# A change to a kernel

A Trainium2 kernel in raw Bass. Each change is traced through the code before it is run; then its result is given, and at the end why.

## The inputs

The reference program's inputs, by name, type and shape:

~~~text
L0_attn_hidden_states: float32 [4, 512, 1024]
L0_attn_Wq: float32 [1024, 1024]
L0_attn_Wk: float32 [1024, 1024]
L0_attn_Wv: float32 [1024, 1024]
L0_attn_Wo: float32 [1024, 1024]
L0_ffn_weight: float32 [1024, 1024]
L0_ffn_bias: float32 [1024]
L0_ffn_gate_w: float32 [8, 1024]
L0_ffn_in_channel_scale: float32 [8, 1024]
L0_ffn_out_channel_scale: float32 [8, 1024]
~~~

## The kernel

This version passes the check below. Parts that the changes do not touch are left out, as marked.

~~~python
from contextlib import ExitStack
import concourse.bass as bass
from concourse import mybir
F32 = mybir.dt.float32
F32R = mybir.dt.float32r
BF16 = mybir.dt.bfloat16
ALU = mybir.AluOpType
ACT = mybir.ActivationFunctionType
AX = mybir.AxisListType
P = 128
BATCH, SEQ, EMBED = 4, 512, 1024
KT = EMBED // P
QT = SEQ // P
# ... lines 14 to 18 left out
STEPS = 2 * 2 * PAIRS
MASK = -1.0e9 / 8.0
PHI, PLO = 0, 1
# ... lines 22 to 26 left out
def raw(ap):
    return ap.bitcast(F32)
def split_matmuls(pe, out, hi_lo_stationary, hi_lo_moving, first=True, final=True):
    (sh, sl), (mh, ml) = hi_lo_stationary, hi_lo_moving
# ... lines 31 to 46 stand in the diff
        moments = sb("ff_moments", [P, 2, 2], F32)
        ln = sb("ff_ln", [P, 7, 2], F32)
        logit_t = sb("ff_logit_t", [2 * EXPERTS, SEQ], F32)
        parts = sb("ff_parts", [P, QT, 2 * EXPERTS], F32)
        route = sb("ff_route", [P, QT, EXPERTS], F32)
        route_e = sb("ff_route_e", [P, QT, EXPERTS], F32)
# ... lines 53 to 60 stand in the diff
        z = keep["z"]
        w_rows = keep["w_stage"]
        w_sign = out_sc[:].rearrange("p a b -> p (a b)").bitcast(BF16).rearrange("p (a n) -> p a n", a=2)
        gate_rows = xs_full[0:EXPERTS, :, :].rearrange("p a b -> p (a b)")
        chan_rows = z
        tr_ps = psum("ff_tr", [P, 2, 4, P])
        small_ps = psum("ff_small", [P, SEQ])
# ... lines 68 to 79 stand in the diff
        gate_mm, gate_sb, gate_tr = sem("ff_gate_mm"), sem("ff_gate_sb"), sem("ff_gate_tr")
        shifted, expd, route_ok, route_tr, route_sb = (sem("ff_shifted"), sem("ff_expd"), sem("ff_route_ok"),
# ... lines 82 to 90 stand in the diff
                slot = X_SLOT[n]
# ... lines 92 to 104 stand in the diff
                sp.dma_start(xn_store[j, :, 1, :, :], raw(xn[j][PLO][:])).then_inc(xn_out[j], 16)
            def store_z(n):
                sp.wait_ge(z_add, n + 1)
                sp.dma_start(z_store[n * P:(n + 1) * P, :], z[:, n % 2, :]).then_inc(z_out[n % 2], 16)
# ... lines 109 to 143 stand in the diff
                sp.wait_ge(xn_out[i], 32)
        @block.tensor
        def _(pe):
# ... lines 147 to 153 stand in the diff
            def gate_w_transposes():
                pe.wait_ge(gate_in, 16)
                for k in range(KT):
                    last = pe.transpose(gate_ps[:, k, :], gate_rows[:, k * P:(k + 1) * P], keep["ident"][0:EXPERTS, 0:EXPERTS])
                last.then_inc(gate_w_tr, 1)
# ... lines 159 to 170 stand in the diff
                hi, lo = xn[j % 2]
                pe.wait_ge(x_lo, 8 * (j + 1))
# ... lines 173 to 178 left out
            def gate_transposes(j):
                pe.wait_ge(gate_sb, 2 * j + 1)
                for t in range(QT):
                    last = pe.transpose(small_ps[:, 16 * t:16 * t + 16], logit_t[:, t * P:(t + 1) * P],
                                        keep["ident"][0:2 * EXPERTS, 0:2 * EXPERTS])
                last.then_inc(gate_tr, 1)
# ... lines 185 to 189 left out
            def in_scale(j, k):
                if k == 0:
                    pe.wait_ge(route_sb, j + 1)
                    pe.wait_ge(x_lo, 8 * (j + 1))
                if k >= 2:
                    pe.wait_ge(scaled, KT * j + k - 1)
                pe.matmul(tr_ps[:, k % 2, :, :], keep["chan_in"][:, k * P:(k + 1) * P], route_t[:, j % 2, :],
                          start=True, stop=True).then_inc(sc_mm, 1)
            def ffn(n, ks):
                j, t = divmod(n, QT)
                tok = slice(t * P, (t + 1) * P)
                for k in ks:
                    if k == 0 and n >= 2:
                        pe.wait_ge(z_mul, n - 1)
                    if k % 4 == 0:
                        h = k // 4
                        if 2 * n + h >= 1:
                            pe.wait_ge(osc_sb, 2 * n + h)
                        pe.matmul(osc_ps[:], route_t[:, j % 2, tok], keep["chan_out"][:, h * HALF:(h + 1) * HALF],
                                  start=True, stop=True).then_inc(osc_mm, 1)
                    if t == 0:
                        pe.wait_ge(xs_l, KT * j + k + 1)
                    for part in (xs_hi, xs_lo):
                        for o in range(2):
                            last = pe.matmul(z_ps[n % 2][:, o, :], part[:, k, tok],
                                             keep["sign_t"][:, k, o * HALF:(o + 1) * HALF],
# ... lines 216 to 218 left out
                if ks[-1] == KT - 1:
                    last.then_inc(z_mm, 1)
            pe.wait_ge(ident_copies, 2)
            sign_transposes(0)
            x_transposes(0)
# ... lines 224 to 247 stand in the diff
                for k in range(4):
                    in_scale(j, k + 4)
                    ffn(QT * j, (k,))
                ffn(QT * j, range(4, 7))
                if more:
                    x_transposes(m)
                ffn(QT * j, range(7, KT))
                ffn(QT * j + 1, range(4))
                if more:
                    x_transposes(m + 1)
# ... lines 258 to 267 left out
                if more:
                    gate_transposes(j + 1)
                ffn(QT * j + 2, range(6, KT))
                ffn(QT * j + 3, range(4))
                if more:
                    route_transposes(j + 1)
                for k in range(4, KT):
                    ffn(QT * j + 3, (k,))
                    if more:
                        in_scale(j + 1, k - 4)
# ... lines 278 to 287 stand in the diff
            def chan_high(c):
                act.wait_ge(chan_in_sem, 8 * 16)
                act.activation(keep[("chan_in", "chan_out")[c]][:], chan_rows[:, c, :], ACT.Copy).then_inc(chan_hi, 1)
            def ln_root(n):
                act.wait_ge(ln_var, n // 2 + 1)
                act.activation(ln[:, 1, :], ln[:, 0, :], ACT.Sqrt).then_inc(ln_sqrt, 1)
            def x_high(n):
                j, t = divmod(n, QT)
                tok = slice(t * P, (t + 1) * P)
                if j >= 2 and t == 0:
                    act.wait_ge(xn_out[j % 2], 32)
                    act.wait_ge(gate_mm, j - 1)
# ... lines 300 to 309 stand in the diff
            def parts_copy(j):
                act.wait_ge(gate_tr, j + 1)
                act.activation(parts[:].rearrange("p t e -> p (t e)"), small_ps[:, 0:QT * 2 * EXPERTS], ACT.Copy).then_inc(gate_sb, 1)
                act.wait_ge(shifted, j + 1)
                act.activation(route_e[:], route[:], ACT.Exp).then_inc(expd, 1)
            def route_copy(j):
                act.wait_ge(route_tr, j + 1)
                act.activation(route_t[:, j % 2, :], small_ps[:], ACT.Copy).then_inc(route_sb, 1)
            def xs_high(j, ks):
                for k in ks:
                    act.wait_ge(scaled, KT * j + k + 1)
                    if j >= 1:
                        if k < KT - 1:
                            act.wait_ge(xs_free, (KT - 1) * (j - 1) + k + 1)
                        else:
                            act.wait_ge(z_mm, QT * j)
                    act.activation(xs_hi[:, k, :], xs_full[:, k % 2, :], ACT.Copy).then_inc(xs_h, 1)
            def out_scale(n, h):
                act.wait_ge(osc_mm, 2 * n + h + 1)
                if n >= 1 and h == 0:
                    act.wait_ge(z_mul, n)
# ... lines 331 to 355 stand in the diff
                n = QT * j
                m = n + QT
# ... lines 358 to 363 stand in the diff
                if more:
                    ln_root(m + 2)
                    x_high(m + 1)
                out_scale(n + 1, 1)
                if more:
                    x_high(m + 2)
                out_scale(n + 2, 0)
                if more:
                    x_high(m + 3)
                if m + 4 < BATCH * QT:
# ... lines 374 to 383 left out
                if more:
                    xs_high(j + 1, range(4))
        @block.vector
        def _(dve):
            chain = [0]
            def then(ins):
                chain[0] += 1
                ins.then_inc(ln_a, 1)
# ... lines 392 to 409 stand in the diff
                    dve.wait_ge(x_in[slot], 16 * X_SLOT[:n + t + 1].count(slot))
                    for h in range(2):
                        last = dve.bn_stats(stats[:, t, h, :], x_tile[n + t][:, h * HALF:(h + 1) * HALF])
                then(last)
                for t in range(2):
                    last = dve.bn_aggr(moments[:, t, :], stats[:, t, :, :])
                then(last)
                dve.tensor_scalar(ln[:, 0, :], moments[:, :, 1], LN_EPS, None, ALU.add).then_inc(ln_var, 1)
                dve.wait_ge(ln_sqrt, n // 2 + 1)
                then(dve.reciprocal(ln[:, 2, :], ln[:, 1, :]))
                then(dve.tensor_tensor(ln[:, 3, :], ln[:, 2, :], ln[:, 2, :], ALU.mult))
                then(dve.tensor_tensor(ln[:, 4, :], ln[:, 3, :], ln[:, 0, :], ALU.mult))
                then(dve.tensor_scalar(ln[:, 5, :], ln[:, 4, :], -0.5, 1.5, ALU.mult, ALU.add))
                then(dve.tensor_tensor(ln[:, 6, :], ln[:, 2, :], ln[:, 5, :], ALU.mult))
                for t in range(2):
                    dve.tensor_scalar(x_tile[n + t], x_tile[n + t], moments[:, t, 0:1], ln[:, 6, t:t + 1],
                                      ALU.subtract, ALU.mult).then_inc(normed, 1)
            def x_low(n):
                j, t = divmod(n, QT)
                tok = slice(t * P, (t + 1) * P)
# ... lines 430 to 436 stand in the diff
                then(dve.tensor_tensor(route[:], parts[:, :, 0:EXPERTS], parts[:, :, EXPERTS:2 * EXPERTS], ALU.add))
                then(dve.tensor_reduce(route_m[:, 0, :], route[:], AX.X, ALU.max))
                dve.tensor_tensor(route[:], route[:], route_m[:, 0, :].unsqueeze(2).to_broadcast([P, QT, EXPERTS]),
                                  ALU.subtract).then_inc(shifted, 1)
# ... lines 441 to 450 left out
                for c in (64, 96):
                    dve.tensor_tensor(route4[:, :, c:c + EXPERTS], route[:], raw(route4[:, :, 0:EXPERTS]),
                                      ALU.subtract).then_inc(route_ok, 1)
            def scale(j, ks):
                for k in ks:
                    dve.wait_ge(sc_mm, KT * j + k + 1)
                    if KT * j + k >= 2:
                        dve.wait_ge(xs_l, KT * j + k - 1)
                    dve.tensor_tensor(xs_full[:, k % 2, :], tr_ps[:, k % 2, :, :].rearrange("p a b -> p (a b)"),
                                      xn_full[:, k, :], ALU.mult).then_inc(scaled, 1)
            def z_scale(n):
                dve.wait_ge(z_mm, n + 1)
                dve.wait_ge(osc_sb, 2 * n + 2)
                if n >= 2:
                    dve.wait_ge(z_out[n % 2], 16 * (n // 2))
                dve.tensor_tensor(z[:, n % 2, :].rearrange("p (a b) -> p a b", a=2), z_ps[n % 2][:], out_sc[:],
                                  ALU.mult).then_inc(z_mul, 1)
            dve.wait_ge(idents, 2)
# ... lines 469 to 494 stand in the diff
                m = n + QT
                scale(j, range(4, KT))
                if more:
                    x_low(m)
                z_scale(n)
                if more:
                    layer_norm(m + 2)
                    x_low(m + 1)
                z_scale(n + 1)
                if more:
                    x_low(m + 2)
                    x_low(m + 3)
                if m + 4 < BATCH * QT:
                    layer_norm(m + 4)
                if more:
                    router(j + 1)
                z_scale(n + 2)
                if more:
                    scale(j + 1, range(4))
                z_scale(n + 3)
        @block.gpsimd
        def _(pool):
            def xs_low(j, ks):
# ... lines 518 to 523 stand in the diff
            pool.memset(keep["ident"][:], 0.0).then_inc(idents, 1)
            pool.wait_ge(idents, 1)
            pool.affine_select(out=keep["ident"][:], in_=keep["ident"][:], compare_op=ALU.not_equal, fill=1.0,
                               base=0, pattern=[[-1, P]], channel_multiplier=1).then_inc(idents, 1)
            pool.memset(chan_rows[:], 0.0).then_inc(chan_zero, 1)
            pool.memset(raw(route4[:]), 0.0).then_inc(route_zero, 1)
            pool.memset(keep["causal"][:], 0.0).then_inc(idents, 1)
# ... lines 531 to 536 stand in the diff
                n = QT * j
                xs_low(j, range(4, KT))
                if j >= 1:
# ... lines 540 to 561 stand in the diff
        rotated = [sb(f"at_rotated{c}", [P, SEQ], F32) for c in range(2)]
        v_t = sb("at_v_t", [P, SEQ], F32)
        qk = sb("at_qk", [P, 2, 6, SEQ], F32R)
# ... lines 565 to 575 left out
        wo_part = [[xn[k // 4][part][:].rearrange("p k n -> p (k n)")[:, (k % 4) * EMBED:(k % 4 + 1) * EMBED]
                    for part in (PHI, PLO)] for k in range(KT)]
        att_raw = rope[:].rearrange("p (a b) n -> p a (b n)", a=2)
        x_tile = keep["z"]
        z_tile = turning[:].rearrange("p a b n -> p a (b n)")
        y_tile = [prob[p][:, 0:EMBED] for p in range(2)]
        proj_ps = [psum(f"at_proj{i}", [P, SEQ]) for i in range(2)]
        score_ps = [psum(f"at_score{i}", [P, SEQ]) for i in range(3)]
        pt_ps = [psum(f"at_pt{i}", [P, SEQ]) for i in range(2)]
# ... lines 585 to 594 stand in the diff
        v_copied, v_tr, v_high, v_ready = sem("at_v_copied"), sem("at_v_tr"), sem("at_v_high"), sem("at_v_ready")
        scored, masked, maxed, expd = sem("at_scored"), sem("at_masked"), sem("at_maxed"), sem("at_expd")
        inverted, normed = sem("at_inverted"), sem("at_normed")
        pt_tr, pt_high, pt_ready = sem("at_pt_tr"), sem("at_pt_high"), sem("at_pt_ready")
        pv_done, half_copied, merged = sem("at_pv_done"), sem("at_half_copied"), sem("at_merged")
        att_out = [sem(f"at_att_out{p}") for p in range(2)]
        wo_in, wo_high = [sem(f"at_wo_in{i}") for i in range(3)], sem("at_wo_high")
        wo_low_pool, wo_low_dve = sem("at_wo_low_pool"), sem("at_wo_low_dve")
        att_in, xz_in = [sem(f"at_att_in{p}") for p in range(2)], [sem(f"at_xz_in{p}") for p in range(2)]
# ... lines 604 to 610 stand in the diff
        WO_ON_DVE = (2, 3, 5, 7)
        TILES = BATCH * QT
# ... lines 613 to 617 left out
        def loop(engine, step):
            step(0, 0, 0)
            step(0, 1, 1)
            with engine.Fori(1, STEPS // 2) as i:
                step(i, 2 * i, 0)
# ... lines 623 to 635 stand in the diff
                sp.dma_start(att_store[a], att_t[parity][:]).then_inc(att_out[parity], 16)
            sp.sem_inc(xn_ok, 2 * PAIRS)
            load_weights(1, 1)
            store(0, 0)
            with sp.Fori(2, PAIRS) as idx:
                load_weights(idx, idx)
                store(2 * idx - 3, 1)
                store(2 * idx - 2, 0)
            load_weights(PAIRS, 0)
            for b in range(2):
                sp.wait_ge(projected, 3 * (2 * PAIRS - 2 + b) + 3)
                for part in (PHI, PLO):
                    sp.dma_start(raw(xn[b][part][:]), xn_store[b, :, part, :, :]).then_inc(xn_in, 16)
                sp.wait_ge(xn_in, 32 * (b + 1))
                sp.sem_inc(xn_ok, 1 if b == 0 else 2 * PAIRS - 1)
# ... lines 651 to 656 left out
            def load_wo(k):
                if k < 3:
                    sp.wait_ge(w_ready[k], 2 * PAIRS)
                else:
                    wait_wo(sp, k - 3)
                sp.dma_start(wo_raw[:, k % 3, :], io["wo"][k * P:(k + 1) * P, :]).then_inc(wo_in[k % 3], 16)
            att_view = att_store.rearrange("(f h b) p n -> f b p h n", f=2, h=PAIRS)
            def load_att(n):
                half, b = divmod(n // QT, 2)
                if n % (TILES // 2) == 0:
                    for p in range(2):
                        sp.wait_ge(att_out[p], 16 * PAIRS * (half + 1))
                if n >= 2:
                    sp.wait_ge(att_split, n - 1)
                tok = slice((n % QT) * P, (n % QT + 1) * P)
# ... lines 672 to 676 left out
            def load_xz(n):
                if n >= 2:
                    sp.wait_ge(y_add, n - 1)
                sp.dma_start(x_tile[:, n % 2, :], io["x"][tile_rows(n), :]).then_inc(xz_in[n % 2], 16)
                sp.dma_start(z_tile[:, n % 2, :], z_store[tile_rows(n), :]).then_inc(xz_in[n % 2], 16)
# ... lines 682 to 689 left out
            for p in range(2):
                sp.wait_ge(keep["z_out"][p], 16 * (TILES // 2))
# ... lines 692 to 709 left out
        def _(pe):
            def project(i, s, b, m, ks=range(KT)):
                bank = (0, 1, 0)[m]
                if ks[0] == 0:
                    if b == 0:
                        pe.wait_ge(w_ready[m], i + 1)
                    if m == 0:
                        pe.wait_ge(xn_ok, s + 1)
# ... lines 718 to 722 left out
                for k in ks:
                    last = split_matmuls(pe, proj_ps[bank][:], (w_hi[m][:, k, :], w_lo[m][:, k, :]), (hi[:, k, :], lo[:, k, :]),
                                         first=(k == 0), final=(k == KT - 1))
                if ks[-1] == KT - 1:
                    last.then_inc(projected, 1)
            def v_transposes(s):
                pe.wait_ge(rot_read, 2 * s + 2)
                pe.wait_ge(v_copied, s + 1)
                for t in range(QT):
                    last = pe.transpose(proj_ps[1][:, t * P:(t + 1) * P], v_t[:, t * P:(t + 1) * P], keep["ident"][:])
                last.then_inc(v_tr, 1)
# ... lines 734 to 739 stand in the diff
                    for t, col in tiles:
                        width = (t + 1) * P
# ... lines 742 to 774 left out
            def step(i, s, b):
# ... lines 776 to 786 left out
                if later(s, 1):
# ... lines 788 to 790 left out
                if later(s, 1):
                    prob_transposes(2 * s - 2, 0, (2,))
                project(i, s, b, 2, range(KT - 3, KT))
# ... lines 794 to 801 stand in the diff
                    if first:
                        wait_wo(pe, k)
                    cols = slice(o * HALF, (o + 1) * HALF)
                    last = split_matmuls(pe, y_ps[p][o][:], (w_hi[p][:, k, :], w_lo[p][:, k, :]),
                                         (wo_part[k][PHI][:, cols], wo_part[k][PLO][:, cols]), first=(k == 0), final=(k == KT - 1))
                if o == 1 and ks[-1] == KT - 1:
# ... lines 808 to 843 left out
        def _(act):
            def weights_high(idx, m):
                act.wait_ge(w_in[m], 16 * idx + 16)
                if not isinstance(idx, int) or idx >= 1:
                    act.wait_ge(projected, 3 * (2 * idx - 1) + m + 1)
                act.activation(w_hi[m][:], w_raw[m], ACT.Copy).then_inc(w_high, 1)
# ... lines 850 to 862 left out
            def v_copy(s):
# ... lines 864 to 866 left out
                act.activation(v_t[:], proj_ps[0][:], ACT.Copy).then_inc(v_copied, 1)
            def v_hi(a, parity):
# ... lines 869 to 871 left out
                act.activation(v_hl[parity][:, :, 0:4:3, :], proj_ps[1][:].rearrange("p (t h d) -> p t h d", t=QT, h=2),
                               ACT.Copy).then_inc(v_high, 1)
# ... lines 874 to 884 left out
            def pt_hi_parts(n, h, uses=(0, 1, 2)):
                for u in uses:
# ... lines 887 to 889 left out
                    act.activation(pt_hi[h][:, 512 * u:512 * u + PT_WIDTH[u]], pt_ps[u % 2][:, 0:PT_WIDTH[u]],
                                   ACT.Copy).then_inc(pt_high, 1)
            def copy_low_half(n, h):
# ... lines 893 to 895 left out
                act.activation(low_half[pair_rows[h], :], out_ps[pair_rows[1 - h], :], ACT.Copy).then_inc(half_copied, 1)
            def wo_hi(k):
                act.wait_ge(wo_in[k % 3], 16 * (k // 3 + 1))
                act.wait_ge(projected, 3 * (STEPS - 1 + k // 4))
                act.activation(wo_part[k][PHI], wo_raw[:, k % 3, :], ACT.Copy).then_inc(wo_high, 1)
            def att_hi(n, p):
# ... lines 902 to 906 left out
                act.activation(w_hi[p][:].rearrange("p k n -> p (k n)"), att_raw[:, p, :], ACT.Copy).then_inc(att_high, 1)
# ... lines 908 to 937 left out
            def next_weights(i, m):
                weights_high(i + 1, m)
            def output_weights(i, m):
# ... lines 941 to 943 left out
                elif m == 1:
                    wo_hi(2)
# ... lines 946 to 953 stand in the diff
                step(i, 2 * i, 0, next_weights)
# ... lines 955 to 980 left out
        def _(dve):
# ... lines 982 to 998 left out
            def v_low(a, parity):
                dve.wait_ge(v_high, a + 1)
                dve.tensor_tensor(v_hl[parity][:, :, 1:3, :], proj_ps[1][:].rearrange("p (t h d) -> p t h d", t=QT, h=2),
                                  raw(v_hl[parity][:, :, 0:4:3, :]), ALU.subtract).then_inc(v_ready, 1)
# ... lines 1003 to 1023 left out
            def pt_low_parts(n, h, uses=(0, 1, 2)):
                for u in uses:
                    dve.wait_ge(pt_high, 3 * n + u + 1)
                    cols = slice(512 * u, 512 * u + PT_WIDTH[u])
                    dve.tensor_tensor(pt_lo[h][:, cols], pt_ps[u % 2][:, 0:PT_WIDTH[u]], raw(pt_hi[h][:, cols]),
                                      ALU.subtract).then_inc(pt_ready, 1)
            def merge(a, n, h, parity):
# ... lines 1031 to 1033 left out
                rows = pair_rows[h]
                dve.tensor_tensor(att_t[parity][rows, :], out_ps[rows, :], low_half[rows, :], ALU.add).then_inc(merged, 1)
            def step(i, s, b):
# ... lines 1037 to 1048 left out
                if later(s, 1):
# ... lines 1050 to 1053 left out
                    normalise(2 * s - 1, 1)
                k_low(s, b)
# ... lines 1056 to 1069 stand in the diff
                dve.wait_ge(wo_high, k + 1)
                dve.tensor_tensor(wo_part[k][PLO], wo_raw[:, k % 3, :], raw(wo_part[k][PHI]), ALU.subtract).then_inc(wo_low_dve, 1)
            def gate(n, p):
                dve.wait_ge(y_mm, n + 1)
                dve.wait_ge(silu_done, n + 1)
                if later(n, 2):
                    dve.wait_ge(y_out[p], 8 * (n - p))
                elif n == 0:
# ... lines 1078 to 1082 left out
                dve.tensor_tensor(y_tile[p], y_tile[p], x_tile[:, p, :], ALU.add).then_inc(y_add, 1)
# ... lines 1084 to 1105 left out
        def _(pool):
            def rotate(s, c):
                pool.wait_ge(rot_read, 2 * s + c + 1)
                pool.tensor_tensor(swapped[c][:], swapped[c][:], rope[:, 2 * c + 1, :], ALU.mult).then_inc(rot_a, 1)
# ... lines 1110 to 1113 left out
            def weights_low(idx, m):
                pool.wait_ge(w_high, 3 * idx + m + 1)
                pool.tensor_tensor(w_lo[m][:], w_raw[m], raw(w_hi[m][:]), ALU.subtract).then_inc(w_ready[m], 1)
            def wo_lo(k):
                pool.wait_ge(wo_high, k + 1)
                pool.tensor_tensor(wo_part[k][PLO], wo_raw[:, k % 3, :], raw(wo_part[k][PHI]), ALU.subtract).then_inc(wo_low_pool, 1)
            def att_lo(n, p):
                pool.wait_ge(att_high, n + 1)
                pool.tensor_tensor(w_lo[p][:].rearrange("p k n -> p (k n)"), att_raw[:, p, :],
                                   raw(w_hi[p][:]).rearrange("p k n -> p (k n)"), ALU.subtract).then_inc(att_split, 1)
            def step(i, s, b, last=False):
# ... lines 1125 to 1127 left out
                elif b == 1:
# ... lines 1129 to 1131 left out
                    wo_lo(1)
                    att_lo(0, 0)
# ... lines 1134 to 1144 stand in the diff
            with pool.Fori(1, STEPS // 2 - 1) as i:
                step(i, 2 * i, 0)
# ... lines 1147 to 1156 left out
def later(count, least):
    return not isinstance(count, int) or count >= least
def build(nc, x, wq, wk, wv, wo, weight, bias, gate_w, in_scale, out_scale, rope, out):
    io = {"x": x.rearrange("b s e -> (b s) e"), "wq": wq, "wk": wk, "wv": wv, "wo": wo, "weight": weight, "bias": bias,
          "gate_w": gate_w, "in_scale": in_scale, "out_scale": out_scale, "rope": rope}
    xn_store = nc.dram_tensor("xn_store", (2, P, 2, KT, SEQ), F32, kind="Internal").ap()
    z_store = nc.dram_tensor("z_store", (BATCH * SEQ, EMBED), F32, kind="Internal").ap()
    att_store = nc.dram_tensor("att_store", (STEPS, P, SEQ), F32, kind="Internal").ap()
# ... lines 1165 to 1177 stand in the diff
                keep["chan_in"] = sb(with_ffn, "chan_in", [P, EMBED], F32R)
# ... lines 1179 to 1186 stand in the diff
    import numpy as np
    inv_freq = (np.float32(1.0) / np.float32(10000.0) ** (np.arange(0, HEAD_DIM, 2, dtype=np.float32) / np.float32(HEAD_DIM))).astype(np.float32)
    angle = (np.arange(SEQ, dtype=np.float32)[None, :] * inv_freq[:, None]).astype(np.float32)
# ... lines 1190 to 1192 left out
def kernel(**inputs):
# ... lines 1194 to 1203 left out
    rope = rope_table()
# ... lines 1205 to 1210 left out
~~~

## The check

Each version is built for the chip and then run in the instruction-level simulator with its race detector on. The run must end, and the outputs must be finite and agree with the reference within bounds. A version can fail by a data race, a semaphore race, a deadlock, NaN or inf, wrong values, a read of memory that it has not written, or a refusal by the build. The simulator fills memory that was never written with NaN and refuses most reads of bytes that still belong to an earlier tile.

## Change 1, to the kernel above

~~~diff
--- before.py
+++ after.py
@@ -31,16 +31,15 @@
     pe.matmul(out, sh, mh, start=first, stop=False)
     pe.matmul(out, sh, ml, start=False, stop=False)
     return pe.matmul(out, sl, mh, start=False, stop=final)
-def ffn_block(nc, io, keep, xn, xn_store, z_store):
+def ffn_block(nc, block, io, keep, xn, xn_store, z_store):
     with ExitStack() as ctx:
         def sb(name, shape, dt):
             return ctx.enter_context(nc.sbuf_tensor(name, shape, dt))
         def psum(name, shape, dt=F32):
             return ctx.enter_context(nc.psum_tensor(name, shape, dt))
-        def sem(name):
-            return ctx.enter_context(nc.semaphore(name))
-        x_tiles = sb("ff_x", [P, 3, EMBED], F32)
-        X_SLOT = (0, 1, 2, 0, 1, 2, 3, 4, 0, 5, 1, 2, 0, 3, 4, 5)
+        sem = keep["sem"]
+        x_tiles, xn_full, xs_full = keep["x_tiles"], keep["xn_full"], keep["xs_full"]
+        X_SLOT = (0, 1, 2, 5, 0, 1, 2, 5, 3, 4, 0, 1, 2, 5, 3, 4)
         x_slots = [x_tiles[:, i, :] for i in range(3)] + [keep["w_stage"][:, i, :] for i in range(3)]
         x_tile = [x_slots[slot] for slot in X_SLOT]
         stats = sb("ff_stats", [P, 2, 2, 6], F32)
@@ -53,8 +52,6 @@
         route_m = sb("ff_route_m", [P, 3, QT], F32)
         route4 = sb("ff_route4", [P, QT, P], F32R)
         route_t = sb("ff_route_t", [P, 2, SEQ], F32R)
-        xn_full = sb("ff_xn_full", [P, KT, SEQ], F32)
-        xs_full = sb("ff_xs_full", [P, 2, SEQ], F32)
         xs_hi = sb("ff_xs_hi", [P, KT, SEQ], F32R)
         xs_lo = sb("ff_xs_lo", [P, KT, SEQ], F32R)
         out_sc = sb("ff_out_sc", [P, 2, HALF], F32)
@@ -68,12 +65,15 @@
         z_ps = [psum(f"ff_z_ps{i}", [P, 2, HALF]) for i in range(2)]
         osc_ps = psum("ff_osc_ps", [P, HALF])
         sign_ps = [z_ps[i][:, 0, :].bitcast(BF16).rearrange("p (k n) -> p k n", k=KT) for i in range(2)]
+        def x_bank(n, b):
+            return z_ps[b][:, 1, :].rearrange("p (k n) -> p k n", k=4) if n in (1, 3) else tr_ps[:, b, :, :]
         gate_ps = osc_ps[:, 0:KT * EXPERTS].rearrange("p (k e) -> p k e", k=KT)
-        w_in = [sem(f"ff_w_in{i}") for i in range(3)]
+        w_in = [sem(f"ff_w_in{i}") for i in range(2)]
         bias_in, chan_in_sem, gate_in = sem("ff_bias_in"), sem("ff_chan_in"), sem("ff_gate_in")
         chan_zero, idents, ident_copies = sem("ff_chan_zero"), sem("ff_idents"), sem("ff_ident_copies")
-        signed, sign_tr, sign_copied = sem("ff_signed"), sem("ff_sign_tr"), sem("ff_sign_copied")
+        signed, sign_tr, sign_copied = sem("ff_signed"), sem("ff_sign_tr"), [sem(f"ff_sign_copied{i}") for i in range(2)]
         gate_w_tr, gate_w_hi, chan_hi, tables = sem("ff_gate_w_tr"), sem("ff_gate_w_hi"), sem("ff_chan_hi"), sem("ff_tables")
+        chan_lo = sem("ff_chan_lo")
         x_in = [sem(f"ff_x_in{i}") for i in range(6)]
         ln_a, ln_var, ln_sqrt, normed = sem("ff_ln_a"), sem("ff_ln_var"), sem("ff_ln_sqrt"), sem("ff_normed")
         x_tr, x_hi, x_lo, xn_out = sem("ff_x_tr"), sem("ff_x_hi"), sem("ff_x_lo"), [sem(f"ff_xn_out{i}") for i in range(2)]
@@ -82,9 +82,8 @@
                                                        sem("ff_route_tr"), sem("ff_route_sb"))
         route_zero = sem("ff_route_zero")
         sc_mm, scaled, xs_h, xs_l, xs_free = sem("ff_sc_mm"), sem("ff_scaled"), sem("ff_xs_h"), sem("ff_xs_l"), sem("ff_xs_free")
-        z_mm, osc_mm, osc_sb, z_mul, z_add = sem("ff_z_mm"), sem("ff_osc_mm"), sem("ff_osc_sb"), sem("ff_z_mul"), sem("ff_z_add")
+        z_mm, osc_mm, osc_sb, z_mul, z_add = sem("ff_z_mm"), sem("ff_osc_mm"), sem("ff_osc_sb"), sem("ff_z_mul"), keep["z_add"]
         z_out = keep["z_out"]
-        block = ctx.enter_context(nc.Block())
         @block.sync
         def _(sp):
             def load(n):
@@ -92,13 +91,13 @@
                 before = [i for i in range(n) if X_SLOT[i] == slot]
                 if before:
                     sp.wait_ge(x_tr, 2 * (before[-1] + 1))
-                elif slot >= 3:
+                elif slot in (3, 4):
                     sp.wait_ge(signed, KT)
                 sp.dma_start(x_tile[n], io["x"][n * P:(n + 1) * P, :]).then_inc(x_in[slot], 16)
             def load_rows(t):
-                if t >= 3:
-                    sp.wait_ge(signed, t - 2)
-                sp.dma_start(w_rows[:, t % 3, :], io["weight"][t * P:(t + 1) * P, :]).then_inc(w_in[t % 3], 16)
+                if t >= 2:
+                    sp.wait_ge(signed, t - 1)
+                sp.dma_start(w_rows[:, t % 2, :], io["weight"][t * P:(t + 1) * P, :]).then_inc(w_in[t % 2], 16)
             def store_xn(j):
                 sp.wait_ge(x_lo, 8 * (j + 1))
                 sp.dma_start(xn_store[j, :, 0, :, :], raw(xn[j][PHI][:])).then_inc(xn_out[j], 16)
@@ -109,35 +108,40 @@
             load(0)
             load(1)
             load_rows(0)
+            load(2)
+            load(3)
             load_rows(1)
-            load(2)
             sp.dma_start(gate_rows, io["gate_w"]).then_inc(gate_in, 16)
-            load_rows(2)
-            load(3)
-            load_rows(3)
             sp.wait_ge(chan_zero, 1)
             for c, table in enumerate((io["in_scale"], io["out_scale"])):
                 for r in range(4):
                     sp.dma_start(chan_rows[32 * r:32 * r + EXPERTS, c, :], table).then_inc(chan_in_sem, 16)
+            load_rows(2)
+            load_rows(3)
+            load(4)
+            load(5)
             for t in range(4, KT):
                 load_rows(t)
             sp.dma_start(keep["bias"][:], io["bias"].rearrange("(a n) -> a n", a=1).to_broadcast([P, EMBED])).then_inc(bias_in, 16)
-            for n in range(4, 10):
+            for n in range(6, 10):
                 load(n)
             for j in range(BATCH):
                 if j < 2:
                     store_xn(j)
                 store_z(QT * j)
-                for n in ((10,), (12, 13), (), ())[j]:
+                for n in ((10,), (14,), (), ())[j]:
                     load(n)
                 store_z(QT * j + 1)
-                for n in ((11,), (14, 15), (), ())[j]:
+                for n in ((11, 12, 13), (15,), (), ())[j]:
                     load(n)
                 if j == 2:
                     sp.wait_ge(x_tr, 2 * BATCH * QT)
                     for m, w in enumerate(("wq", "wk", "wv")):
                         rows = w_rows[:, m, :].rearrange("p (k n) -> p k n", k=KT)
                         sp.dma_start(rows, io[w].rearrange("(k p) n -> p k n", p=P)[:, :, 0:P]).then_inc(keep["w_in"][m], 16)
+                if j == BATCH - 1:
+                    sp.wait_ge(xs_l, BATCH * KT)
+                    sp.dma_start(keep["rope"][:], io["rope"].rearrange("c p n -> p c n")).then_inc(keep["rope_in"], 16)
                 store_z(QT * j + 2)
                 store_z(QT * j + 3)
             for i in range(2):
@@ -147,7 +151,7 @@
             def sign_transposes(t):
                 pe.wait_ge(signed, t + 1)
                 if t >= 2:
-                    pe.wait_ge(sign_copied, t - 1)
+                    pe.wait_ge(sign_copied[t % 2], t // 2)
                 for k in range(KT):
                     last = pe.transpose(sign_ps[t % 2][:, k, :], w_sign[:, t % 2, k * P:(k + 1) * P], keep["ident_bf"][:])
                 last.then_inc(sign_tr, 1)
@@ -159,12 +163,14 @@
             def x_transposes(n):
                 pe.wait_ge(normed, n + 1)
                 for b in range(2):
-                    if n >= 1:
+                    if n >= QT:
                         pe.wait_ge(x_lo, 2 * (n - 1) + b + 1)
+                    elif n >= 2:
+                        pe.wait_ge(x_lo, 2 * (n - 2) + b + 1)
                     if n >= QT and n % QT == 0:
                         pe.wait_ge(scaled, KT * (n // QT))
                     for k in range(4):
-                        last = pe.transpose(tr_ps[:, b, k, :], x_tile[n][:, (4 * b + k) * P:(4 * b + k + 1) * P],
+                        last = pe.transpose(x_bank(n, b)[:, k, :], x_tile[n][:, (4 * b + k) * P:(4 * b + k + 1) * P],
                                             keep["ident"][:])
                     last.then_inc(x_tr, 1)
             def gate(j):
@@ -224,24 +230,26 @@
             sign_transposes(1)
             x_transposes(1)
             gate_w_transposes()
+            x_transposes(2)
+            x_transposes(3)
             sign_transposes(2)
-            x_transposes(2)
-            sign_transposes(3)
-            x_transposes(3)
             pe.wait_ge(tables, 1)
             gate(0)
+            sign_transposes(3)
+            gate_transposes(0)
             sign_transposes(4)
-            gate_transposes(0)
             sign_transposes(5)
             route_transposes(0)
-            sign_transposes(6)
-            pe.wait_ge(tables, 5)
+            pe.wait_ge(chan_hi, 2)
+            pe.wait_ge(chan_lo, 4)
             in_scale(0, 0)
             in_scale(0, 1)
-            sign_transposes(7)
+            sign_transposes(6)
             in_scale(0, 2)
             in_scale(0, 3)
-            pe.wait_ge(sign_copied, KT)
+            sign_transposes(7)
+            for i in range(2):
+                pe.wait_ge(sign_copied[i], KT // 2)
             for j in range(BATCH):
                 more = j + 1 < BATCH
                 m = QT * (j + 1)
@@ -278,10 +286,13 @@
         @block.scalar
         def _(act):
             def sign(t):
-                act.wait_ge(w_in[t % 3], 16 * (t // 3 + 1))
+                act.wait_ge(w_in[t % 2], 16 * (t // 2 + 1))
                 if t >= 2:
                     act.wait_ge(sign_tr, t - 1)
-                act.activation(w_sign[:, t % 2, :], w_rows[:, t % 3, :], ACT.Sign).then_inc(signed, 1)
+                act.activation(w_sign[:, t % 2, :], w_rows[:, t % 2, :], ACT.Sign).then_inc(signed, 1)
+            def sign_copy(t):
+                act.wait_ge(sign_tr, t + 1)
+                act.activation(keep["sign_t"][:, :, t * P:(t + 1) * P], sign_ps[t % 2], ACT.Copy).then_inc(sign_copied[0], 1)
             def gate_w_high():
                 act.wait_ge(gate_w_tr, 1)
                 act.activation(keep["gate_t"][:, :, 0:EXPERTS], gate_ps, ACT.Copy).then_inc(gate_w_hi, 1)
@@ -300,10 +311,10 @@
                 for b in range(2):
                     ks = slice(4 * b, 4 * b + 4)
                     act.wait_ge(x_tr, 2 * n + b + 1)
-                    act.activation(xn[j % 2][PHI][:, ks, tok], tr_ps[:, b, :, :], ACT.Copy)
+                    act.activation(xn[j % 2][PHI][:, ks, tok], x_bank(n, b), ACT.Copy)
                     if j >= 1 and t == 0:
                         act.wait_ge(scaled, KT * j)
-                    act.activation(xn_full[:, ks, tok], tr_ps[:, b, :, :], ACT.Copy).then_inc(x_hi, 1)
+                    act.activation(xn_full[:, ks, tok], x_bank(n, b), ACT.Copy).then_inc(x_hi, 1)
             def gate_copy(j):
                 act.wait_ge(gate_mm, j + 1)
                 act.activation(logit_t[:], small_ps[0:2 * EXPERTS, :], ACT.Copy).then_inc(gate_sb, 1)
@@ -331,25 +342,29 @@
                 act.activation(out_sc[:, h, :], osc_ps[:], ACT.Copy).then_inc(osc_sb, 1)
             ln_root(0)
             sign(0)
+            sign(1)
             x_high(0)
-            sign(1)
+            ln_root(2)
             x_high(1)
-            ln_root(2)
+            sign_copy(0)
+            gate_w_high()
             sign(2)
-            gate_w_high()
-            sign(3)
             x_high(2)
             x_high(3)
-            sign(4)
-            gate_copy(0)
-            sign(5)
             chan_high(0)
             chan_high(1)
+            sign_copy(2)
+            sign(3)
+            ln_root(4)
+            gate_copy(0)
+            sign(4)
+            sign(5)
             parts_copy(0)
+            sign_copy(4)
             sign(6)
             route_copy(0)
             sign(7)
-            ln_root(4)
+            sign_copy(6)
             xs_high(0, range(4))
             for j in range(BATCH):
                 more = j + 1 < BATCH
@@ -358,6 +373,13 @@
                 out_scale(n, 0)
                 xs_high(j, range(4, KT))
                 out_scale(n, 1)
+                if not more:
+                    act.wait_ge(scaled, BATCH * KT)
+                    act.wait_ge(x_tr, 2 * BATCH * QT)
+                    for m in range(3):
+                        act.wait_ge(keep["w_in"][m], 16)
+                        act.activation(keep["w_hi"][m][:].rearrange("p k n -> p (k n)"), w_rows[:, m, :], ACT.Copy)\
+                           .then_inc(keep["w_high"], 1)
                 if more:
                     x_high(m)
                 out_scale(n + 1, 0)
@@ -392,18 +414,11 @@
                 dve.wait_ge(ln_a, chain[0])
             def sign_copy(t):
                 dve.wait_ge(sign_tr, t + 1)
-                dve.tensor_copy(keep["sign_t"][:, :, t * P:(t + 1) * P], sign_ps[t % 2]).then_inc(sign_copied, 1)
+                dve.tensor_copy(keep["sign_t"][:, :, t * P:(t + 1) * P], sign_ps[t % 2]).then_inc(sign_copied[1], 1)
             def gate_w_low():
                 dve.wait_ge(gate_w_hi, 1)
                 dve.tensor_tensor(keep["gate_t"][:, :, EXPERTS:2 * EXPERTS], gate_ps,
                                   raw(keep["gate_t"][:, :, 0:EXPERTS]), ALU.subtract).then_inc(tables, 1)
-            def chan_low(c):
-                name = ("chan_in", "chan_out")[c]
-                dve.wait_ge(chan_hi, c + 1)
-                for r in (1, 3):
-                    rows = slice(32 * r, 32 * r + 32)
-                    dve.tensor_tensor(keep[name][rows, :], chan_rows[rows, c, :], raw(keep[name][rows, :]),
-                                      ALU.subtract).then_inc(tables, 1)
             def layer_norm(n):
                 for t in range(2):
                     slot = X_SLOT[n + t]
@@ -430,7 +445,7 @@
                 for b in range(2):
                     dve.wait_ge(x_hi, 2 * n + b + 1)
                     ks = slice(4 * b, 4 * b + 4)
-                    dve.tensor_tensor(xn[j % 2][PLO][:, ks, tok], tr_ps[:, b, :, :], raw(xn[j % 2][PHI][:, ks, tok]),
+                    dve.tensor_tensor(xn[j % 2][PLO][:, ks, tok], x_bank(n, b), raw(xn[j % 2][PHI][:, ks, tok]),
                                       ALU.subtract).then_inc(x_lo, 1)
             def router(j):
                 dve.wait_ge(gate_sb, 2 * j + 2)
@@ -469,26 +484,20 @@
             dve.tensor_copy(keep["ident_r"][:], keep["ident"][:]).then_inc(ident_copies, 1)
             dve.tensor_copy(keep["ident_bf"][:], keep["ident"][:]).then_inc(ident_copies, 1)
             layer_norm(0)
-            sign_copy(0)
+            layer_norm(2)
             x_low(0)
+            x_low(1)
             sign_copy(1)
-            x_low(1)
-            layer_norm(2)
             gate_w_low()
-            sign_copy(2)
             x_low(2)
+            x_low(3)
+            layer_norm(4)
             sign_copy(3)
-            x_low(3)
-            sign_copy(4)
-            chan_low(0)
             router(0)
-            chan_low(1)
+            scale(0, range(2))
             sign_copy(5)
-            sign_copy(6)
-            layer_norm(4)
-            scale(0, range(2))
+            scale(0, range(2, 4))
             sign_copy(7)
-            scale(0, range(2, 4))
             for j in range(BATCH):
                 more = j + 1 < BATCH
                 n = QT * j
@@ -518,6 +527,13 @@
                 for k in ks:
                     pool.wait_ge(xs_h, KT * j + k + 1)
                     pool.tensor_tensor(xs_lo[:, k, :], xs_full[:, k % 2, :], raw(xs_hi[:, k, :]), ALU.subtract).then_inc(xs_l, 1)
+            def chan_low(c):
+                name = ("chan_in", "chan_out")[c]
+                pool.wait_ge(chan_hi, c + 1)
+                for r in (1, 3):
+                    rows = slice(32 * r, 32 * r + 32)
+                    pool.tensor_tensor(keep[name][rows, :], chan_rows[rows, c, :], raw(keep[name][rows, :]),
+                                      ALU.subtract).then_inc(chan_lo, 1)
             def z_bias(n):
                 pool.wait_ge(z_mul, n + 1)
                 pool.tensor_tensor(z[:, n % 2, :], z[:, n % 2, :], keep["bias"][:], ALU.add).then_inc(z_add, 1)
@@ -531,6 +547,9 @@
             pool.wait_ge(idents, 3)
             pool.affine_select(out=keep["causal"][:], in_=keep["causal"][:], compare_op=ALU.is_ge, fill=MASK,
                                base=0, pattern=[[-1, P]], channel_multiplier=1).then_inc(idents, 1)
+            pool.wait_ge(idents, 4)
+            chan_low(0)
+            chan_low(1)
             xs_low(0, range(4))
             pool.wait_ge(bias_in, 16)
             for j in range(BATCH):
@@ -540,22 +559,25 @@
                     z_bias(n - 1)
                 for t in range(3):
                     z_bias(n + t)
+                    if j == BATCH - 1:
+                        pool.wait_ge(keep["w_high"], t + 1)
+                        pool.tensor_tensor(keep["w_lo"][t][:].rearrange("p k n -> p (k n)"), w_rows[:, t, :],
+                                           raw(keep["w_hi"][t][:]).rearrange("p k n -> p (k n)"), ALU.subtract)\
+                            .then_inc(keep["w_ready"][t], 1)
                 if j + 1 < BATCH:
                     xs_low(j + 1, range(4))
                 else:
                     z_bias(n + 3)
-def attention_block(nc, io, keep, xn, xn_store, z_store, att_store, out):
+def attention_block(nc, block, io, keep, xn, xn_store, z_store, att_store, out):
     with ExitStack() as ctx:
         def sb(name, shape, dt):
             return ctx.enter_context(nc.sbuf_tensor(name, shape, dt))
         def psum(name, shape):
             return ctx.enter_context(nc.psum_tensor(name, shape, F32))
-        def sem(name):
-            return ctx.enter_context(nc.semaphore(name))
+        sem = keep["sem"]
         w_raw = [keep["w_stage"][:, m, :].rearrange("p (k n) -> p k n", k=KT) for m in range(3)]
-        w_hi = [sb(f"at_w_hi{m}", [P, KT, P], F32R) for m in range(3)]
-        w_lo = [sb(f"at_w_lo{m}", [P, KT, P], F32R) for m in range(3)]
-        rope = sb("at_rope", [P, 4, SEQ], F32)
+        w_hi, w_lo = keep["w_hi"], keep["w_lo"]
+        rope = keep["rope"]
         turning = sb("at_turning", [P, 2, 2, SEQ], F32)
         swapped = [turning[:, 0, c, :] for c in range(2)]
         turned = [turning[:, 1, c, :] for c in range(2)]
@@ -585,10 +607,9 @@
         out_ps = psum("at_out", [P, SEQ])
         y_ps = [proj_ps, score_ps[0:2]]
         w_in = keep["w_in"]
-        w_high, w_ready = sem("at_w_high"), [sem(f"at_w_ready{m}") for m in range(3)]
-        rope_in, xn_in, xn_ok = sem("at_rope_in"), sem("at_xn_in"), sem("at_xn_ok")
+        w_high, w_ready, rope_in = keep["w_high"], keep["w_ready"], keep["rope_in"]
+        xn_in, xn_ok = sem("at_xn_in"), sem("at_xn_ok")
         zeroed = sem("at_zeroed")
-        w_first = sem("at_w_first")
         projected = sem("at_projected")
         rot_read, rot_a, rot_b, rot_done = sem("at_rot_read"), sem("at_rot_a"), sem("at_rot_b"), sem("at_rot_done")
         high_done, qk_ready = sem("at_high_done"), sem("at_qk_ready")
@@ -604,7 +625,6 @@
         att_high, att_split, y_mm = sem("at_att_high"), sem("at_att_split"), sem("at_y_mm")
         silu_done, y_mul, y_add = sem("at_silu_done"), sem("at_y_mul"), sem("at_y_add")
         y_out = [sem(f"at_y_out{p}") for p in range(2)]
-        block = ctx.enter_context(nc.Block())
         w_dram = [io[w].rearrange("(k p) n -> p k n", p=P) for w in ("wq", "wk", "wv")]
         pair_rows = (slice(0, HEAD_DIM), slice(HEAD_DIM, 2 * HEAD_DIM))
         swap_mask = [i ^ 1 for i in range(32)]
@@ -623,13 +643,10 @@
                 step(i, 2 * i + 1, 1)
         @block.sync
         def _(sp):
-            sp.dma_start(rope[:], io["rope"].rearrange("c p n -> p c n")).then_inc(rope_in, 16)
             def load_weights(idx, pair):
                 for m in range(3):
                     if not isinstance(idx, int) or idx >= 1:
                         sp.wait_ge(w_ready[m], idx)
-                        if isinstance(idx, int) and idx == 1:
-                            sp.wait_ge(w_first, m + 1)
                     sp.dma_start(w_raw[m], w_dram[m][:, :, bass.ts(pair, P)]).then_inc(w_in[m], 16)
             def store(a, parity):
                 sp.wait_ge(merged, 2 * a + 2)
@@ -734,6 +751,8 @@
             def scores(a, h, parity):
                 n = 2 * a + h
                 pe.wait_ge(qk_ready, 2 * a + 2)
+                if not later(a, 2):
+                    pe.wait_ge(zeroed, 4)
                 for bank, tiles in enumerate(SCORE_BANKS):
                     if later(n, 1):
                         pe.wait_ge(expd, 3 * (n - 1) + bank + 1)
@@ -794,8 +813,6 @@
                 if later(s, 1):
                     values(s - 1, 2 * s - 2, 0, 1 - b)
                     prob_transposes(2 * s - 1, 1, (0, 1))
-            pe.wait_ge(zeroed, 4)
-            pe.wait_ge(w_first, 3)
             loop(pe, step)
             def output(n, p, o, ks, first=False, final=False):
                 for k in ks:
@@ -946,8 +963,6 @@
                     wo_hi(3)
                 elif m == 4:
                     att_hi(0, 0)
-            for m in range(3):
-                weights_high(0, m)
             step(0, 0, 0, next_weights)
             step(0, 1, 1, next_weights)
             with act.Fori(1, STEPS // 2 - 1) as i:
@@ -1056,14 +1071,10 @@
                 if later(s, 1):
                     pt_low_parts(2 * s - 1, 1, (0, 1))
                     merge(s - 1, 2 * s - 2, 0, 1 - b)
+            dve.wait_ge(keep["z_add"], BATCH * QT)
             for p in range(2):
                 dve.memset(raw(k_l0[p][0][HEAD_DIM:P, :]), 0.0).then_inc(zeroed, 1)
                 dve.memset(raw(k_l0[p][1][0:HEAD_DIM, :]), 0.0).then_inc(zeroed, 1)
-            for m in range(3):
-                dve.wait_ge(w_high, m + 1)
-                half = slice(KT // 2, KT)
-                dve.tensor_tensor(w_lo[m][:, half, :], w_raw[m][:, half, :], raw(w_hi[m][:, half, :]), ALU.subtract)\
-                   .then_inc(w_first, 1)
             dve.wait_ge(rope_in, 16)
             loop(dve, step)
             def wo_lo(k):
@@ -1134,11 +1145,6 @@
                 elif b == 1:
                     weights_low(i + 1, 1)
                     weights_low(i + 1, 2)
-            for m in range(3):
-                pool.wait_ge(w_high, m + 1)
-                half = slice(0, KT // 2)
-                pool.tensor_tensor(w_lo[m][:, half, :], w_raw[m][:, half, :], raw(w_hi[m][:, half, :]), ALU.subtract)\
-                    .then_inc(w_ready[m], 1)
             pool.wait_ge(rope_in, 16)
             step(0, 0, 0)
             step(0, 1, 1)
@@ -1165,13 +1171,25 @@
     with ExitStack() as whole:
         def sb(ctx, name, shape, dt):
             return ctx.enter_context(nc.sbuf_tensor(name, shape, dt))
-        keep = {"ident": sb(whole, "ident", [P, P], F32), "ident_r": sb(whole, "ident_r", [P, P], F32R),
+        def sem(name):
+            return whole.enter_context(nc.semaphore(name))
+        block = whole.enter_context(nc.Block())
+        keep = {"sem": sem, "ident": sb(whole, "ident", [P, P], F32), "ident_r": sb(whole, "ident_r", [P, P], F32R),
                 "ident_bf": sb(whole, "ident_bf", [P, P], BF16), "causal": sb(whole, "causal", [P, P], F32)}
         with ExitStack() as with_xn:
             keep["w_stage"] = sb(with_xn, "w_stage", [P, 3, EMBED], F32)
             keep["z"] = sb(with_xn, "z", [P, 2, EMBED], F32)
-            keep["z_out"] = [with_xn.enter_context(nc.semaphore(f"z_out{i}")) for i in range(2)]
-            keep["w_in"] = [with_xn.enter_context(nc.semaphore(f"w_in{m}")) for m in range(3)]
+            with ExitStack() as early:
+                keep["xn_full"] = sb(early, "xn_full", [P, KT, SEQ], F32)
+                keep["x_tiles"] = sb(early, "x_tiles", [P, 3, EMBED], F32)
+                keep["xs_full"] = sb(early, "xs_full", [P, 2, SEQ], F32)
+            keep["w_hi"] = [sb(with_xn, f"w_hi{m}", [P, KT, P], F32R) for m in range(3)]
+            keep["w_lo"] = [sb(with_xn, f"w_lo{m}", [P, KT, P], F32R) for m in range(3)]
+            keep["rope"] = sb(with_xn, "rope_table", [P, 4, SEQ], F32)
+            keep["z_out"] = [sem(f"z_out{i}") for i in range(2)]
+            keep["w_in"] = [sem(f"w_in{m}") for m in range(3)]
+            keep["w_high"], keep["w_ready"] = sem("w_high"), [sem(f"w_ready{m}") for m in range(3)]
+            keep["rope_in"], keep["z_add"] = sem("rope_in"), sem("z_add")
             xn = [[sb(with_xn, f"xn{b}_{part}", [P, KT, SEQ], F32R) for part in ("hi", "lo")] for b in range(2)]
             with ExitStack() as with_ffn:
                 keep["sign_t"] = sb(with_ffn, "sign_t", [P, KT, EMBED], F32R)
@@ -1179,8 +1197,8 @@
                 keep["chan_out"] = sb(with_ffn, "chan_out", [P, EMBED], F32R)
                 keep["gate_t"] = sb(with_ffn, "gate_t", [P, KT, 2 * EXPERTS], F32R)
                 keep["bias"] = sb(with_ffn, "bias", [P, EMBED], F32)
-                ffn_block(nc, io, keep, xn, xn_store, z_store)
-            attention_block(nc, io, keep, xn, xn_store, z_store, att_store, out.rearrange("b s e -> (b s) e"))
+                ffn_block(nc, block, io, keep, xn, xn_store, z_store)
+            attention_block(nc, block, io, keep, xn, xn_store, z_store, att_store, out.rearrange("b s e -> (b s) e"))
 _INS = ['L0_attn_hidden_states', 'L0_attn_Wq', 'L0_attn_Wk', 'L0_attn_Wv', 'L0_attn_Wo', 'L0_ffn_weight', 'L0_ffn_bias',
         'L0_ffn_gate_w', 'L0_ffn_in_channel_scale', 'L0_ffn_out_channel_scale']
 def rope_table():
~~~

### Trace

1. Hunks, in order.
- `ffn_block` takes a shared `block` and `keep["sem"]`. `x_tiles`, `xn_full` and `xs_full` come from `keep`, and `X_SLOT` changes.
- `x_bank` puts tiles 1 and 3 in `z_ps[b][:, 1, :]`.
- `w_in` has two members, `sign_copied` two, and `chan_lo` is new.
- SP: weight rows use `t % 2`; loads are reordered; `rope` is loaded in the last batch.
- PE: waits and prologue order change.
- ACT: even sign copies move here, and `w_hi` is made in the last batch.
- DVE: odd sign copies only, `chan_low` removed, two layer norms back to back.
- Pool: `chan_low` and `w_lo` arrive.
- Attention: same block; `w_first` and the first weight split go; `zeroed` moves into `scores`; DVE waits on `z_add`.
- `build`: an `early` stack is released before `w_hi`, `w_lo` and `rope` are allocated.

2. Bytes of the overlay. Early: `xn_full` 16384, `x_tiles` 12288, `xs_full` 4096, total 32768. Late: `w_hi` 12288, `w_lo` 12288, `rope` 8192, total 32768. Each phase held the same 32768 bytes before, so neither phase grows. With released space reused in order, `w_hi` lies on `xn_full`. `w_lo[0]` lies on its last 4096 bytes, `w_lo[1]` and `w_lo[2]` on x slots 0 and 1, and `rope` on x slot 2 and `xs_full`.

3. Can `w_hi` overwrite live `xn_full`? ACT waits `scaled` 32, which is the last `scale(3, 7)`, the last reader. It then waits `x_tr` 32, the last read of x slots. Pool writes `w_lo[t]` only after `w_high` t+1, and so inherits both. The stage rows are loaded at j = 2 after `x_tr` 32, and ACT waits `w_in[m]` 16. For `rope`, SP has already passed `x_tr` 32 and adds `xs_l` 32. Pool's last read of `xs_full` follows `xs_h`, so ACT's read is covered as well. The overlay closes.

4. Loads by hand. Tile 4 uses slot 0 after `x_tr` 2; tile 5 needs 4; tile 6 needs 6; tile 7 in slot 5 needs 8. Tiles 8 and 9 take stage rows 0 and 1 after `signed` 8. Slot 5 is stage row 2, which `t % 2` never touches. Tiles 10 to 13 need `x_tr` 10, 12, 14, 16, and tiles 14 and 15 need 18 and 20. Does SP block on tile 13 before `store_z(2)`? Transposing tile 7 needs `layer_norm(6)`, which comes before `z_scale(1)`, and x copies around `out_scale(2, 0)`. `z_scale(2)` and `z_scale(3)` need only stores 0 and 1, already issued. `layer_norm(10)`, `(12)` and `(14)` all follow loads issued without needing them. No cycle appears.

5. Weight rows: `load_rows(2)` waits `signed` 1 and `load_rows(7)` waits 6, each the sign of the row two earlier. `w_in[t % 2]` reaches 16, 32, 48, 64 as waited. The copy counts are also exact: `sign_transposes(6)` waits `sign_copied[0]` 3 (copies 0, 2, 4), and `(7)` waits `sign_copied[1]` 3 (copies 1, 3, 5).

6. PSUM. In allocation order `tr_ps` takes banks 0–1, `small_ps` 2, `z_ps` 3–4 and 5–6, `osc_ps` 7. Sign copies use banks 3 and 5; tiles 1 and 3 use 4 and 6, so they do not share a bank. Tile 2 waits `x_lo` 1 and 2 (tile 0), tile 3 waits 3 and 4 (tile 1), and tile 4 waits 7 and 8. ACT reads first and DVE waits `x_hi`, so the two readers, which the Trainium skill's page on PSUM says would collide in one bank, never overlap. `z_ps` is first used by `ffn` after `gate(0)` waited `x_lo` 8 and both sign counts reached 4. The bf16 PSUM read by ACT is legal by the same page.

7. DVE runs `layer_norm(0)` directly before `layer_norm(2)`. Is `moments` overwritten while the last normalising instruction reads it? The new `bn_stats` goes through `then(last)`, and DVE waits `ln_a` before `bn_aggr` writes `moments`. The Vector queue is strict FIFO and drains after each operation. `ln[:, 1, :]` is rewritten by ACT only after `ln_var` 2, which comes later still. Closed.

8. Prologue deadlock, ACT order. `x_high(0)` needs `sign_transposes(0)` and `normed` 1; `ln_root(2)` needs tiles 2 and 3, loaded with no wait. `x_high(1)` needs no DVE result. `gate_w_high` follows gate transposes. `x_high(2)` needs `x_low(0)`; `x_high(3)` needs `x_low(1)`; both are available after `layer_norm(2)`. `sign_copy(2)` needs `signed` 3, already made. `ln_root(4)` precedes `gate_copy(0)`, and DVE reaches `layer_norm(4)` after `x_low(3)`. `parts_copy(0)` needs the router, after `sign_copy(3)`, whose transposes need only `sign(3)`.

9. The remainder. `route_copy(0)` needs `sign_transposes(5)`: `signed` 6 and copy 3, both done. `sign_copy(6)` needs `sign_transposes(6)`, placed after two `in_scale` calls with no `scaled` wait, and its copy 4 is done. Only then does ACT run `xs_high`, while DVE's `scale(0, 2)` waits `xs_l` 1. PE did not need that scale for `sign_transposes(6)`. `sign_transposes(7)` needs copy 5, placed before `scale(0, 2)`. No cycle.

10. `chan_low` on Pool: both operands are SBUF, partitions 32–63 and 96–127, four increments; PE waits `chan_lo` 4 before `in_scale`. Later z writes over `chan_rows` depend on that PE work. `tables` is now incremented once in the printed code and its printed wait is 1.

11. The barrier between phases is gone. SP increments `xn_ok` only after `store_z(15)`, hence `z_add` 16, which follows the last `z_mul`, `osc_sb` and PE work. PE projects only after `xn_ok` and `w_ready[m]` 1, and printed ACT and Pool attention work follows `projected` or `rot_read`. DVE's first memsets wait `z_add` 16, so Pool's read of `bias` is over. `scores` waits `zeroed` 4 for a = 0, its first pair. Reloading `w_raw` waits `w_ready[m]` 1, and DVE no longer reads it. `weights_low(1, m)` waits 3 + m + 1, matching three earlier `w_high` increments.

12. Some first writes in attention's `step` bodies lie in left-out lines. Two functions per engine in one block, tensors used after release, and semaphores released before the block ends rest on the builder; the Trainium skill does not say how it treats them.

13. No printed dependency fails. The riskiest new access is `w_hi` and `w_lo` over `xn_full` and the x slots, closed by `act.wait_ge(scaled, BATCH * KT)` and `act.wait_ge(x_tr, 2 * BATCH * QT)`. Next is attention's reuse of feed-forward memory, closed by `z_add` 16. The forecast is a pass, with the left-out lines and builder behaviour as the remaining risk.

Verdict before the run: it passes the check (chance of passing: 79 in 100).

### Result

The version passed the check.

## Why change 1 passed

A near version deadlocked:

~~~text
DeadlockException: Deadlock detected!
simulate(): machine quiescent with 72 timeline(s) still parked — deadlock:
  core 0 I-1228: parked on SemWait { wait: SyncWait { sync_type: semaphore, id: 112, ant_name: Some("ff_w_in1"), wait_mode: sem_ge_imm, wait_value: Some(16), wait_reg: None }, receive_overhead_ns: 8 }
  core 0 I-1623: parked on SemWait { wait: SyncWait { sync_type: semaphore, id: 133, ant_name: Some("ff_x_in5"), wait_mode: sem_ge_imm, wait_value: Some(16), wait_reg: None }, receive_overhead_ns: 7 }
[cut]
~~~

From that version to this one:

~~~diff
--- before.py
+++ after.py
@@ -92,5 +92,5 @@
                 if before:
                     sp.wait_ge(x_tr, 2 * (before[-1] + 1))
-                elif slot >= 3:
+                elif slot in (3, 4):
                     sp.wait_ge(signed, KT)
                 sp.dma_start(x_tile[n], io["x"][n * P:(n + 1) * P, :]).then_inc(x_in[slot], 16)
@@ -548,4 +548,5 @@
             pool.affine_select(out=keep["causal"][:], in_=keep["causal"][:], compare_op=ALU.is_ge, fill=MASK,
                                base=0, pattern=[[-1, P]], channel_multiplier=1).then_inc(idents, 1)
+            pool.wait_ge(idents, 4)
             chan_low(0)
             chan_low(1)
~~~

The easiest place to break is SP's reordered prologue. `X_SLOT[3]` is now 5, and `load(3)` is issued before `load_rows(1)`. Under the old test `elif slot >= 3:`, `load(3)` would wait for `signed` 8. Of the weight rows, SP has by then issued only `load_rows(0)`, so ACT can make one sign and then stops in `sign(1)`, waiting for `ff_w_in1` 16. The load that would raise it is `load_rows(1)`, behind SP's own wait. DVE stops as well, because `layer_norm(2)` needs tile 3 in slot 5.

The near version's message shows both ends: I-1228 parked on `ff_w_in1` 16 (likely `sign(1)`) and I-1623 on `ff_x_in5` 16 (likely `layer_norm(2)`). SP's own wait is not in the printed part.

`elif slot in (3, 4):` removes the wait for slot 5. The other line that differs, `pool.wait_ge(idents, 4)`, only adds a wait, so it cannot have removed the deadlock. That is also safe for the data. Slot 5 is `w_stage` row 2, and `load_rows` now writes only `w_rows[:, t % 2, :]`, rows 0 and 1. Slots 3 and 4 are those two rows, and tiles 8 and 9 still wait for `signed` 8, issued after all rows.

The deciding rule comes from the code: a wait on one engine's stream must not need an instruction placed behind it in that stream. The message shows two waits held up by it; SP's own wait is read from the code.

The trace in hindsight. The forecast was right. Step 4 closed the data side ("Slot 5 is stage row 2, which `t % 2` never touches") and step 8 the order side ("tiles 2 and 3, loaded with no wait"), but step 13 did not name this as a main risk.

Two statements in step 8 are false. "`x_high(1)` needs no DVE result": it waits `x_tr` 3 and 4, and `x_transposes(1)` waits `normed` 2 from `layer_norm(0)`. "whose transposes need only `sign(3)`": `sign_transposes(3)` also waits `sign_copied[1]` 1, from DVE's `sign_copy(1)`. Both are met earlier.

Steps 4, 11 and 12 leaned on left-out lines. The pass settles step 12's doubts about builder and simulator acceptance of the shared block and released tensors; a chip run is not run.

To carry over. When loads are reordered or a buffer slot is remapped, evaluate each load's guard with its new slot number, and check that the awaited count does not need a load issued later on the same queue. Before dropping a guard, check who still writes that slot.
